# Ordering the reuse of the single yhat buffer in the tail of a hand-synchronised linear-attention kernel

A Trainium2 kernel in raw Bass, reviewed for correctness before it was run.

## The reference

~~~python
import numpy as np
import jax
import jax.numpy as jnp
def _softmax(x, axis=-1):
    return jax.nn.softmax(x, axis=axis)
def _gelu(x):
    return jax.nn.gelu(x, approximate=True)
def _silu(x):
    return jax.nn.silu(x)
def _sigmoid(x):
    return jax.nn.sigmoid(x)
def _layernorm(x, axis=-1, eps=1e-05):
    m = jnp.mean(x, axis=axis, keepdims=True)
    v = jnp.var(x, axis=axis, keepdims=True)
    return (x - m) / jnp.sqrt(v + eps)
def _scatter_add(tgt, idx, src, axis=0):
    return tgt.at[idx].add(src)
def _segment_sum(src, seg, n):
    return jax.ops.segment_sum(src, seg, n)
kernel_name = 'mk_cond_seq_d1_seqx_r4_1c38c2'
def setup_inputs(seed: int=0):
    np.random.seed(seed)
    _w = jnp.asarray
    def _rec_inputs():
        import jax
        import jax.numpy as jnp
        _rk = jax.random.key(seed)
        x = -0.0003929 + 0.9999 * jax.random.normal(jax.random.fold_in(_rk, 1), (8, 256, 256), jnp.float32)
        _lenS = 256 - jax.random.randint(jax.random.fold_in(_rk, 7), (8,), 0, max(1, 256 // 4) + 1, jnp.int32)
        _lenS2 = 256 - jax.random.randint(jax.random.fold_in(_rk, 8), (8,), 0, max(1, 256 // 4) + 1, jnp.int32)
        cond_1024 = 0.0061147 + 1.02565 * jax.random.normal(jax.random.fold_in(_rk, 11), (8, 256), jnp.float32)
        return (x, cond_1024)
    x, cond_1024 = _rec_inputs()
    def _L0_cond_setup():
        import jax, jax.numpy as jnp
        import numpy as np
        H = 16
        EPS = 1e-05
        def layer_norm(x, g, b):
            mu = jnp.mean(x, axis=-1, keepdims=True)
            var = jnp.var(x, axis=-1, keepdims=True)
            return (x - mu) * jax.lax.rsqrt(var + EPS) * g + b
        key = jax.random.key(seed)
        ks = jax.random.split(key, 8)
        B, T, D, TE = (4, 1024, 256, 256)
        s = 0.02
        return {'x': jax.random.normal(ks[0], (B, T, D), jnp.float32), 'emb': jax.random.normal(ks[1], (B, 1, TE), jnp.float32), 'gate_msa': jax.random.normal(ks[2], (B, 1, D), jnp.float32), 'norm_g': jnp.ones((D,), jnp.float32), 'norm_b': jnp.zeros((D,), jnp.float32), 'Wq': jax.random.normal(ks[3], (D, D), jnp.float32) * s, 'bq': jnp.zeros((D,), jnp.float32), 'Wk': jax.random.normal(ks[4], (D, D), jnp.float32) * s, 'bk': jnp.zeros((D,), jnp.float32), 'Wv': jax.random.normal(ks[5], (D, D), jnp.float32) * s, 'bv': jnp.zeros((D,), jnp.float32), 'emb_W': jax.random.normal(ks[6], (TE, 2 * D), jnp.float32) * s, 'emb_b': jnp.zeros((2 * D,), jnp.float32), 'sn_g': jnp.ones((D,), jnp.float32), 'sn_b': jnp.zeros((D,), jnp.float32), 'out_W': jax.random.normal(ks[7], (D, D), jnp.float32) * s, 'out_b': jnp.zeros((D,), jnp.float32)}
    _L0_cond_all = _L0_cond_setup()
    _L0_cond_in = {k: v for k, v in _L0_cond_all.items() if k in ('norm_g', 'norm_b', 'Wq', 'bq', 'Wk', 'bk', 'Wv', 'bv', 'emb_W', 'emb_b', 'sn_g', 'sn_b', 'out_W', 'out_b')}
    del _L0_cond_all
    return {'x': x, 'cond_1024': cond_1024, 'L0_cond_norm_g': _L0_cond_in['norm_g'], 'L0_cond_norm_b': _L0_cond_in['norm_b'], 'L0_cond_Wq': _L0_cond_in['Wq'], 'L0_cond_bq': _L0_cond_in['bq'], 'L0_cond_Wk': _L0_cond_in['Wk'], 'L0_cond_bk': _L0_cond_in['bk'], 'L0_cond_Wv': _L0_cond_in['Wv'], 'L0_cond_bv': _L0_cond_in['bv'], 'L0_cond_emb_W': _L0_cond_in['emb_W'], 'L0_cond_emb_b': _L0_cond_in['emb_b'], 'L0_cond_sn_g': _L0_cond_in['sn_g'], 'L0_cond_sn_b': _L0_cond_in['sn_b'], 'L0_cond_out_W': _L0_cond_in['out_W'], 'L0_cond_out_b': _L0_cond_in['out_b']}
def reference(x, cond_1024, L0_cond_norm_g, L0_cond_norm_b, L0_cond_Wq, L0_cond_bq, L0_cond_Wk, L0_cond_bk, L0_cond_Wv, L0_cond_bv, L0_cond_emb_W, L0_cond_emb_b, L0_cond_sn_g, L0_cond_sn_b, L0_cond_out_W, L0_cond_out_b):
    import jax
    import jax.numpy as jnp
    def _L0_cond_ref(x, emb, gate_msa, norm_g, norm_b, Wq, bq, Wk, bk, Wv, bv, emb_W, emb_b, sn_g, sn_b, out_W, out_b):
        import jax, jax.numpy as jnp
        import numpy as np
        H = 16
        EPS = 1e-05
        def layer_norm(x, g, b):
            mu = jnp.mean(x, axis=-1, keepdims=True)
            var = jnp.var(x, axis=-1, keepdims=True)
            return (x - mu) * jax.lax.rsqrt(var + EPS) * g + b
        B, T, D = x.shape
        dh = D // H
        xn = layer_norm(x, norm_g, norm_b)
        q = (xn @ Wq + bq).reshape(B, T, H, dh)
        k = (xn @ Wk + bk).reshape(B, T, H, dh)
        v = (xn @ Wv + bv).reshape(B, T, H, dh)
        q = jax.nn.softmax(q, axis=-1)
        k = jax.nn.softmax(k, axis=1)
        ctx = jnp.einsum('bnhd,bnhl->bhdl', k, v)
        y = jnp.einsum('bnhd,bhdl->bnhl', q, ctx).reshape(B, T, D)
        emb_out = jax.nn.silu(emb) @ emb_W + emb_b
        scale, shift = jnp.split(emb_out, 2, axis=-1)
        h = layer_norm(y, sn_g, sn_b) * (1.0 + scale) + shift
        h = jax.nn.silu(h) @ out_W + out_b
        return x + gate_msa * h
    x = _L0_cond_ref(x, cond_1024[:, None, :], cond_1024[:, None, :], L0_cond_norm_g, L0_cond_norm_b, L0_cond_Wq, L0_cond_bq, L0_cond_Wk, L0_cond_bk, L0_cond_Wv, L0_cond_bv, L0_cond_emb_W, L0_cond_emb_b, L0_cond_sn_g, L0_cond_sn_b, L0_cond_out_W, L0_cond_out_b)
    return x
_drawn_inputs = setup_inputs
def setup_inputs(seed=0):
    import zlib
    import numpy as np
    out = dict(_drawn_inputs(seed))
    spreads = {'L0_cond_norm_g': (1.0, 0.6),
     'L0_cond_norm_b': (0.0, 0.315),
     'L0_cond_bq': (0.0, 0.8),
     'L0_cond_bk': (0.0, 2.0),
     'L0_cond_bv': (0.0, 0.1),
     'L0_cond_emb_b': (0.0, 0.1),
     'L0_cond_sn_g': (1.0, 0.2),
     'L0_cond_sn_b': (0.0, 0.407),
     'L0_cond_out_b': (0.0, 0.1)}
    factors = {'L0_cond_Wq': 8.0, 'L0_cond_Wk': 8.0}
    for name, (base, spread) in spreads.items():
        noise = np.random.default_rng([zlib.crc32(name.encode()), seed]).standard_normal(out[name].shape)
        drawn = base * np.exp(spread * noise) if base else spread * noise
        out[name] = jnp.asarray(drawn.astype(out[name].dtype))
    for name, factor in factors.items():
        out[name] = (out[name] * factor).astype(out[name].dtype)
    return out
~~~

## The kernel before

This version failed with a data race:

~~~text
RaceCondition: Single-core race (core 0)
WRITE(yhat) without proper synchronization with prior op READ(yhat) which is PE instruction #519, but this WRITE is only synchronized with PE instructions through #506.
Prior Instruction I-596 :  PE Matmult wait:S[yhat_done]>=14 out=[dt.float32@ps_t_set:[[512, 128], [1, 128]]] in=[dt.float32@ident_set:[[128, 128], [1, 128]], dt.float32@yhat_set:[[512, 128], [1, 128]]] start_tensor_calc=True stop_tensor_calc=True is_transpose=True tile_size=(128, 128) tile_position=(0, 0) 
Current Instruction I-1066 : DVE TensorScalarPtr wait:S[rstd2_done]>=8 out=[dt.float32@yhat_set:[[512, 128], [1, 256]]] in=[dt.float32@y_set:[[512, 128], [1, 256]], dt.float32@mv2_set:[[4, 128], [1, 1]], dt.float32@rstd2_set:[[2, 128], [1, 1]]] op0=AluOpType.subtract reverse0=False op1=AluOpType.mult reverse1=False apply_transpose=False is_tensor_scalar_addr=False is_scalar_tensor_tensor=False is_tensor_tensor_scan=False negate_second_output=False  update:S[yhat_done]++1
~~~

~~~python
from contextlib import ExitStack
import numpy as np
import concourse.bass as bass
from concourse import mybir
F32 = mybir.dt.float32
F32R = mybir.dt.float32r
ALU = mybir.AluOpType
ACT = mybir.ActivationFunctionType
AX = mybir.AxisListType
P = 128
HEADS = 16
EPS = 1e-5
def linear_attention_block(nc, x, cond, wq, wk, wv, emb_w, out_w, out_b, vectors, bqv, out):
    B, N, D = x.shape
    T, C = N // P, D // P
    DH = D // HEADS
    HC = P // DH
    W = DH + 1
    assert T == 2 and C == 2 and B % 2 == 0 and B >= 4
    ctx = ExitStack()
    with ctx:
        def sb(name, shape, dt=F32):
            return ctx.enter_context(nc.sbuf_tensor(name, shape, dt))
        def psum(name, shape):
            return ctx.enter_context(nc.psum_tensor(name, shape, F32))
        def sem(name):
            return ctx.enter_context(nc.semaphore(name))
        w_raw = {n: sb(f"w{n}_raw", [P, C, D]) for n in "qkvo"}
        w_hi = {n: sb(f"w{n}_hi", [P, C, D], F32R) for n in "qkvo"}
        w_lo = {n: sb(f"w{n}_lo", [P, C, D], F32R) for n in "qkvo"}
        emb_sb = sb("emb_sb", [P, C, 2 * D])
        NV = 2 * B + 14
        vec = sb("vec", [P, NV])
        at = 2 * B
        cond_v = vec[:, 0:at].rearrange("p (b c) -> p c b", c=C)
        g_v, b_v, bk_v, sng_v, snb_v = (vec[:, at + 2 * k:at + 2 * k + 2] for k in range(5))
        embb_v = vec[:, at + 10:at + 14]
        bqv_row = sb("bqv_row", [1, 2, D])
        outb_bc = sb("outb_bc", [P, D])
        gate_bc = sb("gate_bc", [P, B, D])
        ident = sb("ident", [P, P])
        ones = sb("ones", [P, P])
        head_mask = sb("head_mask", [P, HC, W])
        minus_half = sb("minus_half", [P, 2])
        bias_sel = sb("bias_sel", [P, P], F32R)
        bias_row0 = sb("bias_row0", [P, P])
        bq_rows = sb("bq_rows", [P, D], F32R)
        bq_hi = sb("bq_hi", [P, D], F32R)
        ck_sb = sb("ck_sb", [P, C])
        cv_blk = sb("cv_blk", [P, C, HC, DH])
        silu_e = sb("silu_e", [P, C, B])
        silu_1e = sb("silu_1e", [P, C, B])
        silu_r = sb("silu_r", [P, C, B])
        silu_c = sb("silu_c", [P, C, B])
        emb_o = sb("emb_o", [P, 2 * C, B])
        scale1 = sb("scale1", [P, C, B])
        shift_t = sb("shift_t", [P, C, B])
        h_scale = sb("h_scale", [P, B, C])
        h_bias = sb("h_bias", [P, B, C])
        x_all = sb("x_all", [P, B, T, D])
        h_all = sb("h_all", [P, B, C, N])
        st1 = sb("st1", [P, T, 6])
        mv1 = sb("mv1", [P, T, 2])
        ve1 = sb("ve1", [P, T])
        rstd1 = sb("rstd1", [P, T])
        nmr1 = sb("nmr1", [P, T])
        xhat = sb("xhat", [P, T, D])
        xt_hi = sb("xt_hi", [P, 2, C, N], F32R)
        xt_lo = sb("xt_lo", [P, 2, C, N], F32R)
        kmax0 = sb("kmax0", [P, C])
        kmax = sb("kmax", [P, C])
        kbias = sb("kbias", [P, C])
        ksum = sb("ksum", [P, C])
        krec = sb("krec", [P, C])
        ek = sb("ek", [P, C, N])
        ek_tok = sb("ek_tok", [P, T, D])
        qmax = sb("qmax", [P, T, HEADS])
        q_sh = sb("q_sh", [P, T, D])
        eq = sb("eq", [P, C, N])
        v_tok = sb("v_tok", [P, T, D])
        ctx_m = sb("ctx_m", [P, C, HC, DH])
        ctx_bd = sb("ctx_bd", [P, C, HC, W])
        qrec = sb("qrec", [P, T, HEADS])
        y = sb("y", [P, T, D])
        st2 = sb("st2", [P, T, 6])
        mv2 = sb("mv2", [P, T, 2])
        ve2 = sb("ve2", [P, T])
        rstd2 = sb("rstd2", [P, T])
        yhat = sb("yhat", [P, T, D])
        gob = sb("gob", [P, D])
        s_f = sb("s_f", [P, B, C, N])
        s_hi = sb("s_hi", [P, B, C, N], F32R)
        s_lo = sb("s_lo", [P, B, C, N], F32R)
        o_g = sb("o_g", [P, 2, T, D])
        ps_x = psum("ps_x", [P, C, N])
        ps_k = psum("ps_k", [P, C, N])
        ps_q = psum("ps_q", [P, T, D])
        ps_v = psum("ps_v", [P, T, D])
        ps_t = psum("ps_t", [P, T, D])
        ps_cb = psum("ps_cb", [P, 512])
        ps_c = ps_cb[:, 0:C * P].rearrange("p (c n) -> p c n", c=C)
        ps_y = psum("ps_y", [P, 2, 512])
        ps_o = (ps_q, ps_v)
        x_in = [sem("x0_in"), sem("x1_in"), sem("x_rest_in")]
        w_in = {n: sem(f"w{n}_in") for n in "qkvo"}
        vec_in, row_in, gate_in, emb_in = sem("vec_in"), sem("row_in"), sem("gate_in"), sem("emb_in")
        row0_done = sem("row0_done")
        ident_done, mask_done, const_done = sem("ident_done"), sem("mask_done"), sem("const_done")
        w_hi_done, w_lo_done = sem("w_hi_done"), sem("w_lo_done")
        ck_mm_done, cqv_mm_done, emb_mm_done = sem("ck_mm_done"), sem("cqv_mm_done"), sem("emb_mm_done")
        ck_done, bq_rows_done = sem("ck_done"), sem("bq_rows_done")
        cv_done, silu_e_done, silu_c_done = sem("cv_done"), sem("silu_e_done"), sem("silu_c_done")
        small_done, affine_done = sem("small_done"), sem("affine_done")
        xt_mm, k_mm, q_mm, v_mm = sem("xt_mm"), sem("k_mm"), sem("q_mm"), sem("v_mm")
        ekt_mm, qt_mm, ctx_mm, y_mm, yt_mm = (sem(n) for n in ("ekt_mm", "qt_mm", "ctx_mm", "y_mm", "yt_mm"))
        st1_done, mv1_done = sem("st1_done"), sem("mv1_done")
        ve1_done, rstd1_done, xhat_done = sem("ve1_done"), sem("rstd1_done"), sem("xhat_done")
        nmr1_done = sem("nmr1_done")
        xt_hi_done, xt_lo_done = sem("xt_hi_done"), sem("xt_lo_done")
        kmax0_done, kmax_done, kbias_done = sem("kmax0_done"), sem("kmax_done"), sem("kbias_done")
        ek_done, ek_tok_done, krec_done = sem("ek_done"), sem("ek_tok_done"), sem("krec_done")
        qmax_done, q_sh_done, eq_done = sem("qmax_done"), sem("q_sh_done"), sem("eq_done")
        v_done, ctx_m_done, ctx_bd_done = sem("v_done"), sem("ctx_m_done"), sem("ctx_bd_done")
        qrec_done, y_done = sem("qrec_done"), sem("y_done")
        st2_done, mv2_done = sem("st2_done"), sem("mv2_done")
        ve2_done, rstd2_done, yhat_done = sem("ve2_done"), sem("rstd2_done"), sem("yhat_done")
        h_done, gob_done, xres_done = sem("h_done"), sem("gob_done"), sem("xres_done")
        s_f_done, s_hi_done, s_lo_done = sem("s_f_done"), sem("s_hi_done"), sem("s_lo_done")
        o_mm, o_g_done, res_done, stored = sem("o_mm"), sem("o_g_done"), sem("res_done"), sem("stored")
        x_dram = x.rearrange("b (p t) d -> p b t d", t=T)
        out_dram = out.rearrange("b (p t) d -> p b t d", t=T)
        block = ctx.enter_context(nc.Block())
        @block.sync
        def _(sp):
            sp.dma_start(x_all[:, 0, :, :], x_dram[:, 0, :, :]).then_inc(x_in[0], 16)
            for n, w in (("k", wk), ("v", wv)):
                sp.dma_start(w_raw[n][:, :, :], w.rearrange("(c p) n -> p c n", p=P)).then_inc(w_in[n], 16)
            sp.dma_start(x_all[:, 1, :, :], x_dram[:, 1, :, :]).then_inc(x_in[1], 16)
            sp.dma_start(w_raw["q"][:, :, :], wq.rearrange("(c p) n -> p c n", p=P)).then_inc(w_in["q"], 16)
            sp.dma_start(emb_sb[:, :, :], emb_w.rearrange("(c p) n -> p c n", p=P)).then_inc(emb_in, 16)
            sp.dma_start(x_all[:, 2:B, :, :], x_dram[:, 2:B, :, :]).then_inc(x_in[2], 16)
            sp.dma_start(w_raw["o"][:, :, :], out_w.rearrange("(c p) n -> p c n", p=P)).then_inc(w_in["o"], 16)
            sp.dma_start(gate_bc[:, :, :].rearrange("p b d -> p (b d)"),
                         cond.rearrange("b d -> (b d)").partition_broadcast(P)).then_inc(gate_in, 16)
            sp.dma_start(outb_bc[:, :], out_b.partition_broadcast(P)).then_inc(gate_in, 16)
            with sp.Fori(0, B) as b:
                sp.wait_ge(res_done, b + 1)
                sp.dma_start(out_dram[:, b, :, :], x_all[:, b, :, :]).then_inc(stored, 16)
            sp.wait_ge(stored, 16 * B)
        @block.tensor
        def _(pe):
            mm = nc.tensor.matmul
            def three_passes(dst, lhs_hi, lhs_lo, rhs_hi, rhs_lo, last=True):
                passes = [(l, r, c) for c in range(C)
                          for l, r in ((lhs_hi, rhs_hi), (lhs_hi, rhs_lo), (lhs_lo, rhs_hi))]
                for n, (l, r, c) in enumerate(passes):
                    ins = mm(dst, l(c), r(c), start=(n == 0), stop=(last and n == len(passes) - 1))
                return ins
            def transpose_x(i):
                pe.wait_ge(xhat_done, i + 1)
                if not isinstance(i, int) or i >= 2:
                    pe.wait_ge(eq_done, i - 1)
                for c in range(C):
                    for t in range(T):
                        ins = nc.tensor.transpose(ps_x[:, c, t * P:(t + 1) * P],
                                                  xhat[:, t, c * P:(c + 1) * P], ident[:, :])
                ins.then_inc(xt_mm, 1)
            def project_k(i, par):
                pe.wait_ge(xt_hi_done, i + 1)
                pe.wait_ge(xt_lo_done, i + 1)
                for h in range(C):
                    cols = slice(h * P, (h + 1) * P)
                    ins = three_passes(ps_k[:, h, :],
                                       lambda c: w_hi["k"][:, c, cols], lambda c: w_lo["k"][:, c, cols],
                                       lambda c: xt_hi[:, par, c, :], lambda c: xt_lo[:, par, c, :])
                ins.then_inc(k_mm, 1)
            def project_v(i, par):
                for t in range(T):
                    toks = slice(t * P, (t + 1) * P)
                    ins = three_passes(ps_v[:, t, :],
                                       lambda c: xt_hi[:, par, c, toks], lambda c: xt_lo[:, par, c, toks],
                                       lambda c: w_hi["v"][:, c, :], lambda c: w_lo["v"][:, c, :])
                ins.then_inc(v_mm, 1)
            def project_q(i, par):
                for t in range(T):
                    toks = slice(t * P, (t + 1) * P)
                    three_passes(ps_q[:, t, :],
                                 lambda c: xt_hi[:, par, c, toks], lambda c: xt_lo[:, par, c, toks],
                                 lambda c: w_hi["q"][:, c, :], lambda c: w_lo["q"][:, c, :], last=False)
                    if isinstance(i, int) and i == 0 and t == 0:
                        pe.wait_ge(bq_rows_done, 3)
                    ins = mm(ps_q[:, t, :], bias_sel[:, :], bq_rows[:, :], start=False, stop=True)
                ins.then_inc(q_mm, 1)
            def transpose_ek(i):
                pe.wait_ge(ek_done, 2 * (i + 1))
                if not isinstance(i, int) or i >= 2:
                    pe.wait_ge(h_done, i - 1)
                for t in range(T):
                    for h in range(C):
                        ins = nc.tensor.transpose(ps_t[:, t, h * P:(h + 1) * P],
                                                  ek[:, h, t * P:(t + 1) * P], ident[:, :])
                ins.then_inc(ekt_mm, 1)
            def transpose_q(i):
                pe.wait_ge(q_sh_done, i + 1)
                for h in range(C):
                    for t in range(T):
                        ins = nc.tensor.transpose(ps_x[:, h, t * P:(t + 1) * P],
                                                  q_sh[:, t, h * P:(h + 1) * P], ident[:, :])
                ins.then_inc(qt_mm, 1)
            def context(i):
                pe.wait_ge(v_done, i + 1)
                pe.wait_ge(ek_tok_done, i + 1)
                if not isinstance(i, int) or i >= 1:
                    pe.wait_ge(ctx_m_done, 2 * i)
                for h in range(C):
                    cols = slice(h * P, (h + 1) * P)
                    for t in range(T):
                        ins = mm(ps_c[:, h, :], ek_tok[:, t, cols], v_tok[:, t, cols],
                                 start=(t == 0), stop=(t == T - 1))
                ins.then_inc(ctx_mm, 1)
            def attend(i):
                pe.wait_ge(eq_done, i + 1)
                pe.wait_ge(ctx_bd_done, i + 1)
                for t in range(T):
                    for h in range(C):
                        ins = mm(ps_y[:, t, h * HC * W:(h + 1) * HC * W], eq[:, h, t * P:(t + 1) * P],
                                 ctx_bd[:, h, :, :], start=True, stop=True)
                ins.then_inc(y_mm, 1)
            def transpose_y(i):
                pe.wait_ge(yhat_done, 2 * (i + 1))
                for h in range(C):
                    for t in range(T):
                        ins = nc.tensor.transpose(ps_t[:, h, t * P:(t + 1) * P],
                                                  yhat[:, t, h * P:(h + 1) * P], ident[:, :])
                ins.then_inc(yt_mm, 1)
            def step(i, par, second=False, last=False):
                project_k(i, par)
                transpose_q(i - 1)
                if not second:
                    transpose_y(i - 2)
                project_v(i, par)
                if not last:
                    transpose_x(i + 1)
                attend(i - 1)
                transpose_ek(i)
                project_q(i, par)
                context(i)
            def project_out(b):
                pe.wait_ge(s_hi_done, b + 1)
                pe.wait_ge(s_lo_done, b + 1)
                if b >= 2:
                    pe.wait_ge(o_g_done, b - 1)
                for t in range(T):
                    toks = slice(t * P, (t + 1) * P)
                    ins = three_passes(ps_o[b % 2][:, t, :],
                                       lambda c: s_hi[:, b, c, toks], lambda c: s_lo[:, b, c, toks],
                                       lambda c: w_hi["o"][:, c, :], lambda c: w_lo["o"][:, c, :])
                ins.then_inc(o_mm, 1)
            pe.wait_ge(ident_done, 2)
            transpose_x(0)
            pe.wait_ge(vec_in, 16)
            pe.wait_ge(w_in["k"], 16)
            for h in range(C):
                for c in range(C):
                    ins = mm(ps_c[:, 1, h:h + 1], w_raw["k"][:, c, h * P:(h + 1) * P], b_v[:, c:c + 1],
                             start=(c == 0), stop=(c == C - 1))
            ins.then_inc(ck_mm_done, 1)
            pe.wait_ge(w_hi_done, 2)
            pe.wait_ge(w_lo_done, 2)
            project_k(0, 0)
            pe.wait_ge(w_hi_done, 4)
            pe.wait_ge(w_lo_done, 4)
            project_v(0, 0)
            transpose_x(1)
            pe.wait_ge(row_in, 16)
            pe.wait_ge(const_done, 2)
            for k, n in enumerate("qv"):
                pe.wait_ge(w_in[n], 16)
                for c in range(C):
                    mm(ps_y[:, 0, k * D:(k + 1) * D], b_v[:, c:c + 1].to_broadcast([P, P]),
                       w_raw[n][:, c, :], start=(c == 0), stop=False)
                mm(ps_y[:, 0, k * D:(k + 1) * D], ones[0:1, :], bqv_row[:, k, :],
                   start=False, stop=True).then_inc(cqv_mm_done, 1)
            transpose_ek(0)
            pe.wait_ge(w_hi_done, 6)
            pe.wait_ge(w_lo_done, 6)
            project_q(0, 0)
            pe.wait_ge(ck_done, 1)
            context(0)
            pe.wait_ge(silu_c_done, 1)
            pe.wait_ge(emb_in, 16)
            for j in range(2 * C):
                for c in range(C):
                    ins = mm(ps_y[:, 1, j * B:(j + 1) * B], emb_sb[:, c, j * P:(j + 1) * P],
                             silu_c[:, c, :], start=(c == 0), stop=(c == C - 1))
            ins.then_inc(emb_mm_done, 1)
            project_k(1, 1)
            transpose_q(0)
            project_v(1, 1)
            transpose_x(2)
            pe.wait_ge(affine_done, 2)
            attend(0)
            transpose_ek(1)
            project_q(1, 1)
            context(1)
            with pe.Fori(2, B - 3, 2) as i:
                step(i, 0)
                step(i + 1, 1)
            step(B - 2, 0)
            step(B - 1, 1, last=True)
            transpose_q(B - 1)
            attend(B - 1)
            pe.wait_ge(w_lo_done, 7)
            for b in range(B):
                project_out(b)
                if b == 0:
                    transpose_y(B - 2)
                if b == 1:
                    pe.wait_ge(h_done, B - 1)
                    transpose_y(B - 1)
        @block.vector
        def _(dve):
            def stats_x(i, t):
                dve.bn_stats(st1[:, t, :], x_all[:, i, t, :]).then_inc(st1_done, 1)
            def aggregate_x(i):
                dve.drain()
                for t in range(T):
                    dve.bn_aggr(mv1[:, t, :], st1[:, t, :]).then_inc(mv1_done, 1)
            def variance_x(i):
                dve.wait_ge(mv1_done, 2 * (i + 1))
                dve.tensor_scalar(ve1[:, :], mv1[:, :, 1], EPS, None, ALU.add).then_inc(ve1_done, 1)
            def mean_x(i):
                dve.wait_ge(rstd1_done, i + 1)
                if not isinstance(i, int) or i >= 1:
                    dve.wait_ge(xhat_done, i)
                dve.scalar_tensor_tensor(out=nmr1[:, :], in0=mv1[:, :, 0], scalar=-1.0, in1=rstd1[:, :],
                                         op0=ALU.mult, op1=ALU.mult).then_inc(nmr1_done, 1)
            def split_x(i, par):
                dve.wait_ge(xt_hi_done, i + 1)
                dve.tensor_tensor(xt_lo[:, par, :, :], ps_x[:, :, :], xt_hi[:, par, :, :].bitcast(F32),
                                  ALU.subtract).then_inc(xt_lo_done, 1)
            def k_max0(i):
                dve.wait_ge(k_mm, i + 1)
                dve.tensor_reduce(kmax0[:, :], ps_k[:, :, :], AX.X, ALU.max).then_inc(kmax0_done, 1)
            def k_max(i):
                dve.wait_ge(kmax0_done, i + 1)
                dve.tensor_tensor(kmax[:, :], kmax0[:, :], ck_sb[:, :], ALU.add).then_inc(kmax_done, 1)
            def k_bias(i):
                dve.wait_ge(kmax_done, i + 1)
                dve.tensor_tensor(kbias[:, :], ck_sb[:, :], kmax[:, :], ALU.subtract).then_inc(kbias_done, 1)
            def k_reciprocal(i):
                dve.wait_ge(ek_done, 2 * (i + 1))
                dve.reciprocal(krec[:, :], ksum[:, :]).then_inc(krec_done, 1)
            def q_max(i):
                dve.wait_ge(q_mm, i + 1)
                dve.tensor_reduce(qmax[:, :, :], ps_q[:, :, :].rearrange("p t (h d) -> p t h d", d=DH),
                                  AX.X, ALU.max).then_inc(qmax_done, 1)
            def q_shift(i):
                dve.wait_ge(qmax_done, i + 1)
                dve.tensor_tensor(q_sh[:, :, :].rearrange("p t (h d) -> p (t h) d", d=DH),
                                  ps_q[:, :, :].rearrange("p t (h d) -> p (t h) d", d=DH),
                                  qmax[:, :, :].rearrange("p t h -> p (t h)").unsqueeze(2)
                                  .to_broadcast([P, T * HEADS, DH]),
                                  ALU.subtract).then_inc(q_sh_done, 1)
            def mask_context(i):
                dve.wait_ge(ctx_mm, i + 1)
                dve.wait_ge(krec_done, i + 1)
                for h in range(C):
                    dve.scalar_tensor_tensor(out=ctx_m[:, h, :, :],
                                             in0=ps_c[:, h, :].rearrange("p (j d) -> p j d", d=DH),
                                             scalar=krec[:, h:h + 1], in1=head_mask[:, :, 0:DH],
                                             op0=ALU.mult, op1=ALU.mult).then_inc(ctx_m_done, 1)
            def scale_y(i):
                dve.wait_ge(y_mm, i + 1)
                heads = ps_y[:, :, 0:HEADS * W].rearrange("p t (h w) -> p t h w", w=W)
                dve.reciprocal(qrec[:, :, :], heads[:, :, :, DH]).then_inc(qrec_done, 1)
                dve.wait_ge(qrec_done, i + 1)
                dve.tensor_tensor(y[:, :, :].rearrange("p t (h d) -> p t h d", d=DH), heads[:, :, :, 0:DH],
                                  qrec[:, :, :].unsqueeze(3).to_broadcast([P, T, HEADS, DH]),
                                  ALU.mult).then_inc(y_done, 1)
                dve.wait_ge(y_done, i + 1)
                for t in range(T):
                    dve.bn_stats(st2[:, t, :], y[:, t, :]).then_inc(st2_done, 1)
                dve.drain()
                for t in range(T):
                    dve.bn_aggr(mv2[:, t, :], st2[:, t, :]).then_inc(mv2_done, 1)
                dve.wait_ge(mv2_done, 2 * (i + 1))
                dve.tensor_scalar(ve2[:, :], mv2[:, :, 1], EPS, None, ALU.add).then_inc(ve2_done, 1)
            def normalise_y(i):
                dve.wait_ge(rstd2_done, i + 1)
                for t in range(T):
                    dve.tensor_scalar(yhat[:, t, :], y[:, t, :], mv2[:, t, 0:1], rstd2[:, t:t + 1],
                                      ALU.subtract, ALU.mult).then_inc(yhat_done, 1)
            def step(i, par, second=False, last=False, stats=True):
                q_max(i - 1)
                if not last:
                    mean_x(i + 1)
                q_shift(i - 1)
                if not second:
                    normalise_y(i - 2)
                mask_context(i - 1)
                k_max0(i)
                if stats:
                    stats_x(i + 2, 0)
                k_max(i)
                if stats:
                    stats_x(i + 2, 1)
                k_bias(i)
                if stats:
                    aggregate_x(i + 2)
                if not last:
                    split_x(i + 1, 1 - par)
                if stats:
                    variance_x(i + 2)
                k_reciprocal(i)
                scale_y(i - 1)
            def split_s(b):
                dve.wait_ge(s_f_done, b + 1)
                dve.wait_ge(s_hi_done, b + 1)
                dve.tensor_tensor(s_lo[:, b, :, :], s_f[:, b, :, :], s_hi[:, b, :, :].bitcast(F32),
                                  ALU.subtract).then_inc(s_lo_done, 1)
            def gate_o(b, par):
                dve.wait_ge(o_mm, b + 1)
                if not isinstance(b, int) or b >= 2:
                    dve.wait_ge(res_done, b - 1)
                dve.tensor_tensor(o_g[:, par, :, :], ps_o[par][:, :, :],
                                  gate_bc[:, b, :].unsqueeze(1).to_broadcast([P, T, D]),
                                  ALU.mult).then_inc(o_g_done, 1)
            def weight_lo(n, k):
                for c in range(C):
                    dve.wait_ge(w_hi_done, 2 * k + c + 1)
                    dve.scalar_tensor_tensor(out=w_lo[n][:, c, :], in0=w_raw[n][:, c, :], scalar=g_v[:, c:c + 1],
                                             in1=w_hi[n][:, c, :].bitcast(F32), op0=ALU.mult,
                                             op1=ALU.subtract).then_inc(w_lo_done, 1)
            def all_stats(i):
                dve.wait_ge(x_in[min(i, 2)], 16)
                for t in range(T):
                    stats_x(i, t)
                aggregate_x(i)
                variance_x(i)
            all_stats(0)
            mean_x(0)
            dve.wait_ge(vec_in, 16)
            weight_lo("k", 0)
            dve.wait_ge(silu_e_done, 1)
            dve.tensor_scalar(silu_1e[:, :, :], silu_e[:, :, :], 1.0, None, ALU.add).then_inc(small_done, 1)
            dve.wait_ge(small_done, 1)
            dve.reciprocal(silu_r[:, :, :], silu_1e[:, :, :]).then_inc(small_done, 1)
            split_x(0, 0)
            dve.wait_ge(small_done, 2)
            dve.tensor_tensor(silu_c[:, :, :], silu_r[:, :, :], cond_v, ALU.mult).then_inc(silu_c_done, 1)
            weight_lo("v", 1)
            dve.wait_ge(ck_mm_done, 1)
            dve.tensor_tensor(ck_sb[:, :], ps_c[:, 1, 0:C], bk_v, ALU.add).then_inc(ck_done, 1)
            all_stats(1)
            mean_x(1)
            dve.wait_ge(ck_done, 1)
            k_max0(0)
            k_max(0)
            k_bias(0)
            weight_lo("q", 2)
            split_x(1, 1)
            dve.wait_ge(cqv_mm_done, 2)
            dve.tensor_copy(bq_rows[0:64, :], ps_y[0:64, 0, 0:D]).then_inc(bq_rows_done, 1)
            dve.tensor_copy(bq_hi[64:P, :], ps_y[64:P, 0, 0:D]).then_inc(small_done, 1)
            dve.wait_ge(small_done, 3)
            dve.tensor_tensor(bq_rows[64:P, :], ps_y[64:P, 0, 0:D], bq_hi[64:P, :].bitcast(F32),
                              ALU.subtract).then_inc(bq_rows_done, 1)
            k_reciprocal(0)
            all_stats(2)
            dve.wait_ge(mask_done, 3)
            for h in range(C):
                ins = dve.tensor_tensor(cv_blk[:, h, :, :],
                                        ps_y[:, 0, D + h * P:D + (h + 1) * P].rearrange("p (j d) -> p j d", d=DH),
                                        head_mask[:, :, 0:DH], ALU.mult)
            ins.then_inc(cv_done, 1)
            q_max(0)
            mean_x(2)
            q_shift(0)
            mask_context(0)
            k_max0(1)
            dve.wait_ge(emb_mm_done, 1)
            dve.tensor_tensor(emb_o[:, :, :], ps_y[:, 1, 0:2 * C * B].rearrange("p (j b) -> p j b", b=B),
                              embb_v.unsqueeze(2).to_broadcast([P, 2 * C, B]), ALU.add).then_inc(small_done, 1)
            k_max(1)
            dve.wait_ge(small_done, 4)
            dve.tensor_scalar(scale1[:, :, :], emb_o[:, 0:C, :], 1.0, None, ALU.add).then_inc(small_done, 1)
            k_bias(1)
            dve.wait_ge(small_done, 5)
            dve.tensor_tensor(h_scale[:, :, :].rearrange("p b c -> p c b"), scale1[:, :, :],
                              sng_v.unsqueeze(2).to_broadcast([P, C, B]), ALU.mult).then_inc(affine_done, 1)
            dve.tensor_tensor(shift_t[:, :, :], scale1[:, :, :],
                              snb_v.unsqueeze(2).to_broadcast([P, C, B]), ALU.mult).then_inc(small_done, 1)
            stats_x(3, 0)
            dve.wait_ge(small_done, 6)
            dve.tensor_tensor(h_bias[:, :, :].rearrange("p b c -> p c b"), shift_t[:, :, :],
                              emb_o[:, C:2 * C, :], ALU.add).then_inc(affine_done, 1)
            stats_x(3, 1)
            aggregate_x(3)
            split_x(2, 0)
            variance_x(3)
            k_reciprocal(1)
            scale_y(0)
            with dve.Fori(2, B - 3, 2) as i:
                step(i, 0)
                step(i + 1, 1)
            step(B - 2, 0, stats=False)
            step(B - 1, 1, last=True, stats=False)
            q_max(B - 1)
            q_shift(B - 1)
            mask_context(B - 1)
            normalise_y(B - 2)
            split_s(0)
            scale_y(B - 1)
            split_s(1)
            normalise_y(B - 1)
            dve.wait_ge(gate_in, 32)
            gate_o(0, 0)
            split_s(2)
            gate_o(1, 1)
            split_s(3)
            with dve.Fori(2, B - 3, 2) as b:
                for par in (0, 1):
                    gate_o(b + par, par)
                    split_s(b + par + 2)
            gate_o(B - 2, 0)
            gate_o(B - 1, 1)
        @block.scalar
        def _(act):
            def normalise_x(i):
                act.wait_ge(nmr1_done, i + 1)
                if not isinstance(i, int) or i >= 1:
                    act.wait_ge(xt_mm, i)
                for t in range(T):
                    ins = nc.scalar.activation(xhat[:, t, :], x_all[:, i, t, :], ACT.Identity,
                                               scale=rstd1[:, t:t + 1], bias=nmr1[:, t:t + 1])
                ins.then_inc(xhat_done, 1)
            def hi_x(i, par):
                act.wait_ge(xt_mm, i + 1)
                if not isinstance(i, int) or i >= 2:
                    act.wait_ge(q_mm, i - 1)
                nc.scalar.activation(xt_hi[:, par, :, :], ps_x[:, :, :], ACT.Identity).then_inc(xt_hi_done, 1)
            def exp_k(i):
                act.wait_ge(kbias_done, i + 1)
                if not isinstance(i, int) or i >= 1:
                    act.wait_ge(ekt_mm, i)
                    act.wait_ge(krec_done, i)
                for h in range(C):
                    nc.scalar.activation(ek[:, h, :], ps_k[:, h, :], ACT.Exp, bias=kbias[:, h:h + 1],
                                         accum_out=ksum[:, h:h + 1]).then_inc(ek_done, 1)
            def copy_v(i):
                act.wait_ge(v_mm, i + 1)
                if not isinstance(i, int) or i >= 1:
                    act.wait_ge(ctx_mm, i)
                nc.scalar.activation(v_tok[:, :, :], ps_v[:, :, :], ACT.Identity).then_inc(v_done, 1)
            def copy_ek(i):
                act.wait_ge(ekt_mm, i + 1)
                nc.scalar.activation(ek_tok[:, :, :], ps_t[:, :, :], ACT.Identity).then_inc(ek_tok_done, 1)
            def exp_q(i):
                act.wait_ge(qt_mm, i + 1)
                if not isinstance(i, int) or i >= 1:
                    act.wait_ge(y_mm, i)
                nc.scalar.activation(eq[:, :, :], ps_x[:, :, :], ACT.Exp).then_inc(eq_done, 1)
            def affine_y(i):
                act.wait_ge(yt_mm, i + 1)
                for h in range(C):
                    ins = nc.scalar.activation(h_all[:, i, h, :], ps_t[:, h, :], ACT.Identity,
                                               scale=h_scale[:, i, h:h + 1], bias=h_bias[:, i, h:h + 1])
                ins.then_inc(h_done, 1)
            def step(i, par, second=False, last=False):
                if not last:
                    normalise_x(i + 1)
                exp_q(i - 1)
                if not second:
                    affine_y(i - 2)
                exp_k(i)
                copy_v(i)
                if not last:
                    hi_x(i + 1, 1 - par)
                copy_ek(i)
            def silu(b):
                nc.scalar.activation(s_f[:, b, :, :], h_all[:, b, :, :], ACT.Silu).then_inc(s_f_done, 1)
                nc.scalar.activation(s_hi[:, b, :, :], h_all[:, b, :, :], ACT.Silu).then_inc(s_hi_done, 1)
            def weight_hi(n):
                act.wait_ge(w_in[n], 16)
                for c in range(C):
                    nc.scalar.activation(w_hi[n][:, c, :], w_raw[n][:, c, :], ACT.Identity,
                                         scale=g_v[:, c:c + 1]).then_inc(w_hi_done, 1)
            act.dma_start(vec[:, :], vectors).then_inc(vec_in, 16)
            act.dma_start(bqv_row[:, :, :], bqv).then_inc(row_in, 16)
            act.wait_ge(vec_in, 16)
            nc.scalar.activation(silu_e[:, :, :], cond_v, ACT.Exp, scale=-1.0).then_inc(silu_e_done, 1)
            weight_hi("k")
            normalise_x(0)
            hi_x(0, 0)
            weight_hi("v")
            normalise_x(1)
            exp_k(0)
            weight_hi("q")
            hi_x(1, 1)
            copy_v(0)
            copy_ek(0)
            act.wait_ge(w_in["o"], 16)
            nc.scalar.activation(w_hi["o"][:, :, :], w_raw["o"][:, :, :], ACT.Identity).then_inc(w_hi_done, 1)
            step(1, 1, second=True)
            act.wait_ge(affine_done, 2)
            with act.Fori(2, B - 3, 2) as i:
                step(i, 0)
                step(i + 1, 1)
            step(B - 2, 0)
            step(B - 1, 1, last=True)
            exp_q(B - 1)
            act.wait_ge(h_done, B - 2)
            silu(0)
            silu(1)
            affine_y(B - 2)
            silu(2)
            affine_y(B - 1)
            act.wait_ge(h_done, B)
            with act.Fori(3, B) as b:
                silu(b)
        @block.gpsimd
        def _(pool):
            def power(rstd, ve):
                return nc.gpsimd.tensor_tensor(rstd[:, :], ve[:, :], minus_half[:, :], ALU.pow)
            def rstd_x(i):
                pool.wait_ge(ve1_done, i + 1)
                if not isinstance(i, int) or i >= 1:
                    pool.wait_ge(xhat_done, i)
                power(rstd1, ve1).then_inc(rstd1_done, 1)
            def rstd_y(i):
                pool.wait_ge(ve2_done, i + 1)
                power(rstd2, ve2).then_inc(rstd2_done, 1)
            def finish_context(i):
                pool.wait_ge(ctx_m_done, 2 * (i + 1))
                for h in range(C):
                    ins = nc.gpsimd.tensor_tensor(ctx_bd[:, h, :, 0:DH], ctx_m[:, h, :, :],
                                                  cv_blk[:, h, :, :], ALU.add)
                ins.then_inc(ctx_bd_done, 1)
            def residual(i):
                pool.wait_ge(xhat_done, i + 1)
                if not isinstance(i, int) or i >= 1:
                    pool.wait_ge(xres_done, i)
                nc.gpsimd.tensor_tensor(gob[:, :], gate_bc[:, i, :], outb_bc[:, :], ALU.mult).then_inc(gob_done, 1)
                pool.wait_ge(gob_done, i + 1)
                nc.gpsimd.tensor_tensor(x_all[:, i, :, :], x_all[:, i, :, :],
                                        gob[:, :].unsqueeze(1).to_broadcast([P, T, D]),
                                        ALU.add).then_inc(xres_done, 1)
            def step(i, stats=True):
                finish_context(i - 1)
                if stats:
                    rstd_x(i + 2)
                residual(i)
                rstd_y(i - 1)
            def add_residual(b, par):
                pool.wait_ge(o_g_done, b + 1)
                nc.gpsimd.tensor_tensor(x_all[:, b, :, :], o_g[:, par, :, :], x_all[:, b, :, :],
                                        ALU.add).then_inc(res_done, 1)
            nc.gpsimd.memset(minus_half[:, :], -0.5).then_inc(const_done, 1)
            nc.gpsimd.memset(ident[:, :], 0.0).then_inc(ident_done, 1)
            pool.wait_ge(ident_done, 1)
            nc.gpsimd.affine_select(out=ident[:, :], in_=ident[:, :], compare_op=ALU.not_equal, fill=1.0, base=0,
                                    pattern=[[-1, P]], channel_multiplier=1).then_inc(ident_done, 1)
            nc.gpsimd.memset(ones[:, :], 1.0).then_inc(const_done, 1)
            pool.wait_ge(const_done, 2)
            nc.gpsimd.affine_select(out=bias_row0[:, :], in_=ones[:, :], compare_op=ALU.is_equal, fill=0.0, base=0,
                                    pattern=[[0, P]], channel_multiplier=1).then_inc(row0_done, 1)
            pool.wait_ge(row0_done, 1)
            nc.gpsimd.affine_select(out=bias_sel[:, :], in_=bias_row0[:, :], compare_op=ALU.not_equal, fill=1.0,
                                    base=-64, pattern=[[0, P]], channel_multiplier=1).then_inc(bq_rows_done, 1)
            nc.gpsimd.memset(head_mask[:, :, :], 1.0).then_inc(mask_done, 1)
            pool.wait_ge(mask_done, 1)
            for n, (sign, base) in enumerate(((1, 0), (-1, DH - 1))):
                nc.gpsimd.affine_select(out=head_mask[:, :, :], in_=head_mask[:, :, :], compare_op=ALU.is_ge,
                                        fill=0.0, base=base, pattern=[[-sign * DH, HC], [0, W]],
                                        channel_multiplier=sign).then_inc(mask_done, 1)
                pool.wait_ge(mask_done, n + 2)
            rstd_x(0)
            for h in range(C):
                nc.gpsimd.tensor_copy(ctx_bd[:, h, :, DH:W], head_mask[:, :, DH:W]).then_inc(const_done, 1)
            pool.wait_ge(const_done, 4)
            rstd_x(1)
            rstd_x(2)
            pool.wait_ge(w_hi_done, 7)
            nc.gpsimd.tensor_tensor(w_lo["o"][:, :, :], w_raw["o"][:, :, :], w_hi["o"][:, :, :].bitcast(F32),
                                    ALU.subtract).then_inc(w_lo_done, 1)
            pool.wait_ge(cv_done, 1)
            finish_context(0)
            rstd_x(3)
            pool.wait_ge(gate_in, 32)
            residual(0)
            residual(1)
            rstd_y(0)
            with pool.Fori(2, B - 2) as i:
                step(i)
            step(B - 2, stats=False)
            step(B - 1, stats=False)
            finish_context(B - 1)
            rstd_y(B - 1)
            pool.wait_ge(xres_done, B)
            with pool.Fori(0, B - 1, 2) as b:
                add_residual(b, 0)
                add_residual(b + 1, 1)
def kernel(**inputs):
    import concourse.bacc as bacc
    from concourse.bass_utils import run_bass_kernel_spmd
    a = {n.removeprefix("L0_cond_"): np.ascontiguousarray(v) for n, v in inputs.items()}
    vectors = [a[n].reshape(-1, P) for n in ("cond_1024", "norm_g", "norm_b", "bk", "sn_g", "sn_b", "emb_b")]
    a["vectors"] = np.ascontiguousarray(np.concatenate(vectors).T)
    a["bqv"] = np.stack([a["bq"], a["bv"]])[None]
    nc = bacc.Bacc("TRN2", target_bir_lowering=False, num_devices=1)
    arrays, args = {}, []
    for name in ("x", "cond_1024", "Wq", "Wk", "Wv", "emb_W", "out_W", "out_b", "vectors", "bqv"):
        arrays[f"in_{name}"] = a[name]
        args.append(nc.dram_tensor(f"in_{name}", a[name].shape, mybir.dt.from_np(a[name].dtype),
                                   kind="ExternalInput").ap())
    args.append(nc.dram_tensor("out_0", a["x"].shape, F32, kind="ExternalOutput").ap())
    linear_attention_block(nc, *args)
    r = run_bass_kernel_spmd(nc, [arrays], core_ids=[0])
    return r.results[0]["out_0"]
~~~

## The change

The kernel keeps one `yhat` tile: VectorE writes the normalised attention output there and TensorE transposes it into `ps_t`. In the tail, TensorE runs `transpose_y(B - 2)` only after the first output projection, so VectorE must not overwrite `yhat` for batch `B - 1` before that transpose has read it. The change makes VectorE wait on `yt_mm` reaching `B - 1` just before the last `normalise_y`. The wait sits after `split_s(1)`, so useful work still fills the gap.

~~~diff
--- before.py
+++ after.py
@@ -512,8 +512,9 @@
             normalise_y(B - 2)
             split_s(0)
             scale_y(B - 1)
             split_s(1)
+            dve.wait_ge(yt_mm, B - 1)
             normalise_y(B - 1)
             dve.wait_ge(gate_in, 32)
             gate_o(0, 0)
             split_s(2)
~~~

## The check

The check is the build for the chip, then a run in the instruction-level simulator with its race detector on. The run must end, and the outputs must be finite and agree with the reference within bounds. The ways it can end:

A. it passes
B. a data race: two accesses to the same memory (SBUF, PSUM or DRAM) that nothing orders, a PSUM bank conflict among them
C. a semaphore race: a wait that different increments can meet, or an increment or clear that is not ordered with a wait and can change what the wait sees
D. deadlock or hang: instructions wait on each other for ever, whether the build finds the cycle, the simulator stops, or the run times out
E. NaN or inf turns up in an output or on the way
F. wrong values: finite, but they differ from the reference by more than the check allows
G. a read of memory that was never written or still holds another tile's data, or an access out of bounds
H. the build refuses the kernel: no space, an operand or instruction that the hardware rules do not allow, or a check of the builder such as low-precision accumulation
I. the chip stops the program with an error

## The review, before the run

B = 8, T = C = 2 throughout.

**The changed wait, count.** `yt_mm` is incremented once per `transpose_y`, by its last transpose, and only by TensorE. Steps 2 to 7 call `transpose_y(i - 2)`, giving 6. `transpose_y(B - 2)` after `project_out(0)` gives 7. `dve.wait_ge(yt_mm, B - 1)` waits for 7, exactly the reader named in the report (PE #519, `wait:S[yhat_done]>=14`). The old coverage ended at #506, the last matmul of `attend(7)`. The 12 matmuls of `project_out(0)` follow, then #519, so the diagnosis fits. TensorE completes matmuls in order (the Trainium skill, "TensorE: Matmul & The Clock Gate"), so one increment on the last transpose covers all four.

**Other reuses of yhat.** In a step, `normalise_y(i-2)` follows `q_max(i-1)`, which waits `q_mm >= i`. That increment comes after `transpose_y(i-3)` in TensorE's step i-1. `normalise_y(6)` follows `q_max(7)` (`q_mm >= 8`), after `transpose_y(5)`. Both are ordered.

**Deadlock from the new wait.** This place deserves the least trust.
- To reach `yt_mm` = 7, TensorE needs `w_lo_done` 7, `s_hi_done` 1, `s_lo_done` 1 and `yhat_done` 14.
- VectorE has already issued `normalise_y(6)` (2 × 7 = 14) and `split_s(0)`.
- ScalarE's `silu(0)` and `silu(1)` need only `h_done` 6, reached by `affine_y(5)` in step 7.
- `scale_y(7)` needs `y_mm` 8 from `attend(7)`, which precedes `project_out`.
- Nothing TensorE needs for 7 lies behind the wait.

After it, `normalise_y(7)` gives `yhat_done` 16. ScalarE's `affine_y(6)` gives `h_done` 7, and `transpose_y(7)` then gives `yt_mm` 8. `affine_y(7)` gives `h_done` 8, which releases `silu(3..7)`. `split_s(3)` needs `silu(3)`, reached without any later VectorE work. The chain closes.

**Tail code the earlier run may not have reached.**
- `ps_t`: `transpose_y(6)` follows `context(7)`, which waited `ek_tok_done >= 8`. `transpose_y(7)` follows `pe.wait_ge(h_done, B - 1)`.
- `ps_q` and `ps_v` as `ps_o`: the last `q_shift` is covered by `q_sh_done` in `transpose_q(7)`, and the last `copy_v` by `v_done` in `context(7)`. From b = 2, `pe.wait_ge(o_g_done, b - 1)` protects the bank `gate_o(b-2)` reads.
- `o_g`: `gate_o(b)` waits `res_done >= b - 1`, so `add_residual(b-2)` has read that half.
- `s_f`, `s_hi`, `s_lo`, `h_all`: one slice per batch, never reused. `silu(0..2)` is covered by `h_done` 6 and the rest by 8.
- `x_all`: GpSimd waits `xres_done` B before adding, and the store waits `res_done >= b + 1`. The final `stored` wait is 16 × 8, the total.

**Shared semaphores.** `w_lo_done` has increments from VectorE and GpSimd. GpSimd's comes after `rstd_x(2)`, which waits `ve1_done` 3, issued after `weight_lo("q", 2)`, so it cannot stand in for the sixth. `bq_rows_done` is awaited only at its total of 3.

**PSUM.** Six one-bank tensors plus two-bank `ps_y` make eight. Groups sharing a bank run one after another, so a later start clears bits of a finished group only, as the Trainium skill's "PSUM — Partial Sum Buffer" allows.

**Values.**
- The token permutation `(p t)` matches on load and store.
- The K bias cancels in the token softmax, and adding the V bias after normalisation is right because the weights sum to one.
- The `DH` column of `ctx_bd` gives the query denominator, which is at least one after the max shift.
- `h_scale` and `h_bias` reproduce `sn_g`, `sn_b`, scale and shift.
- The three hi/lo passes drop only lo × lo.
- `bq_rows` is fully written before TensorE reads it.

**Build.** One more standalone wait, in the form used throughout.

A 0.91, B 0.03, C 0.01, D 0.015, E 0.005, F 0.02, G 0.003, H 0.005, I 0.002

Forecast: A

## The result

The version passed the check.

## Why

**The changed place.** B is 8. The earlier run decides what was missing: the last write of `yhat` (`wait:S[rstd2_done]>=8`) was ordered only after PE #506, while the reader was #519.

Both numbers can be counted out on TensorE. Over eight batches, before the tail projections:

| work | matmuls or transposes |
|---|---|
| `transpose_x` | 32 |
| `project_k` | 96 |
| `project_v` | 96 |
| `project_q` | 112 |
| `transpose_ek` | 32 |
| `transpose_q` | 32 |
| `context` | 32 |
| `attend` | 32 |
| six `transpose_y` | 24 |
| setup: ck, bq/bv, emb | 4 + 6 + 8 |

The sum is 506, so #506 ends `attend(7)`, whose `y_mm` increment `scale_y(B - 1)` had awaited. `project_out(0)` adds 12, up to #518. #519 is the first transpose of `transpose_y(6)`.

`dve.wait_ge(yt_mm, B - 1)` asks for 7. Steps 2 to 7 give 6, and `transpose_y(B - 2)` gives the seventh on its last transpose. The passing run shows the write is now ordered.

Two slips in the count, both not run:
- `B - 2` is 6, already reached in step 7, so the race would remain.
- `B` is 8. The eighth increment needs `transpose_y(B - 1)`, which waits `yhat_done` 16, and the last two of those stand behind the wait. VectorE and TensorE would stop for ever.

**The place of the wait.** TensorE reaches the seventh increment only after `project_out(0)`, which waits `s_lo_done` 1, then `yhat_done` 14. VectorE issues `normalise_y(B - 2)` and `split_s(0)` before the new wait, so both are available. Placed before either line, the wait would deadlock (not run). Anywhere between `split_s(0)` and `normalise_y(B - 1)`, these counts allow it.

**The same buffer inside the loop.** `normalise_y(i - 2)` has no wait on `yt_mm`. It is ordered through `q_max(i - 1)`: `dve.wait_ge(q_mm, i + 1)` there becomes `q_mm >= i`. TensorE's `project_q(i - 1)` comes after `transpose_y(i - 3)` in the same step. The tail breaks this cover because `transpose_y(B - 2)` moves behind the last `project_q`.

**Code after the failing write.** The earlier report stopped at the race, so it says nothing of what follows. These lines order it, and the passing run found no fault:
- `ps_t`: `pe.wait_ge(h_done, B - 1)` keeps `transpose_y(B - 1)` behind `affine_y(B - 2)`.
- `ps_q` and `ps_v`, reused as `ps_o`: `pe.wait_ge(o_g_done, b - 1)` from b = 2. The first use of each is covered by `q_sh_done` and `v_done`; that of `ps_q` is #507 to #518, which already came before the report.
- `o_g`: `dve.wait_ge(res_done, b - 1)` before a half is rewritten.
- `x_all`: `pool.wait_ge(xres_done, B)` before the final add, then `sp.wait_ge(res_done, b + 1)` before each store.

**Numbers.** The change adds a wait and touches no arithmetic. The outputs agreed with the reference within bounds.

**Not settled.** The result gives neither the error margin nor the time. It does not say whether a different B would hold; the assert allows B = 4, which is not run.

## On a chip

The simulator pass leaves open the ScalarE results on silicon. The Trainium skill ("ScalarE: Activation LUTs") says `Exp` is a table-driven cubic with errors of up to 165 ULP measured on inputs in [1, 2), and this kernel uses `Exp` and `Silu`; nothing shown says whether the simulator reproduces those bits. The `F32R` hi/lo products and the GpSimd `ALU.pow` also have no chip result shown.

## The review in hindsight

The review was right. The deciding step was to count `yt_mm` with real numbers, six from the steps and the seventh from `transpose_y(B - 2)`, and to match that to the named reader: "exactly the reader named in the report (PE #519, `wait:S[yhat_done]>=14`)".

It then took the added wait as a possible deadlock and listed what TensorE needs to reach 7. It closed `yhat_done` 14 and `s_lo_done` 1 with VectorE work already issued, and `s_hi_done` 1 with `silu(0)`, which needs only `h_done` 6; `w_lo_done` 7, listed without its source there, comes from the setup. It concluded: "Nothing TensorE needs for 7 lies behind the wait." That is the argument a new wait requires.

It also went through the tail beyond the reported write, which the earlier report could not vouch for. One figure was stated without its working: that #506 is the last matmul of `attend(7)`. The full count gives 506, so the statement holds.

## What to carry to other kernels

When a single buffer is safe in a steady loop only through another semaphore, check the tail separately: reordering the reader there can take away the cover that the loop relied on. When a wait is added to mend a race, count the increments up to the reader itself, since one too few can leave the race and one too many can wait on work behind the wait. Then list what the awaited engine needs to get there and confirm that the waiting engine has already issued its share, including what any third engine needs from it on the way. A race report covers only what came before it, so read the code after it as well.
